# Reworked tail of the two-layer pipeline: new order of work, PSUM bank maps and residual buffer for the last two pairs

A Trainium2 kernel in raw Bass, reviewed for correctness before it was run.

## The reference

~~~python
import numpy as np
import jax
import jax.numpy as jnp
def _softmax(x, axis=-1):
    return jax.nn.softmax(x, axis=axis)
def _gelu(x):
    return jax.nn.gelu(x, approximate=True)
def _silu(x):
    return jax.nn.silu(x)
def _sigmoid(x):
    return jax.nn.sigmoid(x)
def _layernorm(x, axis=-1, eps=1e-05):
    m = jnp.mean(x, axis=axis, keepdims=True)
    v = jnp.var(x, axis=axis, keepdims=True)
    return (x - m) / jnp.sqrt(v + eps)
def _scatter_add(tgt, idx, src, axis=0):
    return tgt.at[idx].add(src)
def _segment_sum(src, seg, n):
    return jax.ops.segment_sum(src, seg, n)
kernel_name = 'mk_cond_seq_d2_seqx_r2_1e7950'
def setup_inputs(seed: int=0):
    np.random.seed(seed)
    _w = jnp.asarray
    def _rec_inputs():
        import jax
        import jax.numpy as jnp
        _rk = jax.random.key(seed)
        x = 7.22e-05 + 1 * jax.random.normal(jax.random.fold_in(_rk, 1), (32, 128, 512), jnp.float32)
        _lenS = 128 - jax.random.randint(jax.random.fold_in(_rk, 7), (32,), 0, max(1, 128 // 4) + 1, jnp.int32)
        _lenS2 = 128 - jax.random.randint(jax.random.fold_in(_rk, 8), (32,), 0, max(1, 128 // 4) + 1, jnp.int32)
        cond_2048 = 0.00386106 + 1.00199 * jax.random.normal(jax.random.fold_in(_rk, 11), (32, 1024), jnp.float32)
        _validS = jnp.arange(128)[None, :] < _lenS[:, None]
        _validS2 = jnp.arange(128)[None, :] < _lenS2[:, None]
        _causal = jnp.tril(jnp.ones((128, 128), dtype=bool))
        mask_BxS_ff1 = jnp.where(jnp.ones((32, 128), dtype=bool), 1.0, 0.0).astype(jnp.float32)
        mask_BxSx1_fk1 = jnp.where(jnp.ones((32, 128, 1), dtype=bool), 1.0, 0.0).astype(jnp.float32)
        return (x, cond_2048, mask_BxS_ff1, mask_BxSx1_fk1)
    x, cond_2048, mask_BxS_ff1, mask_BxSx1_fk1 = _rec_inputs()
    def _L0_cond_setup():
        import jax, jax.numpy as jnp
        import numpy as np
        B, T, D, H, TE = (8, 512, 512, 16, 1024)
        LN_EPS = 1e-05
        def layer_norm(x, w, b):
            m = jnp.mean(x, axis=-1, keepdims=True)
            v = jnp.var(x, axis=-1, keepdims=True)
            return (x - m) / jnp.sqrt(v + LN_EPS) * w + b
        key = jax.random.key(seed)
        ks = jax.random.split(key, 8)
        s = lambda k, sh: jax.random.normal(k, sh, jnp.float32) * 0.02
        return dict(x=jax.random.normal(ks[0], (B, T, D), jnp.float32), emb=jax.random.normal(ks[1], (B, TE), jnp.float32), src_mask=jnp.ones((B, T), jnp.float32), norm_w=jnp.ones((D,), jnp.float32), norm_b=jnp.zeros((D,), jnp.float32), q_w=s(ks[2], (D, D)), q_b=jnp.zeros((D,), jnp.float32), k_w=s(ks[3], (D, D)), k_b=jnp.zeros((D,), jnp.float32), v_w=s(ks[4], (D, D)), v_b=jnp.zeros((D,), jnp.float32), emb_w=s(ks[5], (TE, 2 * D)), emb_b=jnp.zeros((2 * D,), jnp.float32), sb_norm_w=jnp.ones((D,), jnp.float32), sb_norm_b=jnp.zeros((D,), jnp.float32), out_w=s(ks[6], (D, D)), out_b=jnp.zeros((D,), jnp.float32))
    _L0_cond_all = _L0_cond_setup()
    _L0_cond_in = {k: v for k, v in _L0_cond_all.items() if k in ('norm_w', 'norm_b', 'q_w', 'q_b', 'k_w', 'k_b', 'v_w', 'v_b', 'emb_w', 'emb_b', 'sb_norm_w', 'sb_norm_b', 'out_w', 'out_b')}
    del _L0_cond_all
    def _L1_cond_setup():
        import jax, jax.numpy as jnp
        import numpy as np
        B, T, D, H, TE = (4, 1024, 512, 8, 1024)
        EPS = 1e-05
        def _ln(x, w, b):
            m = jnp.mean(x, axis=-1, keepdims=True)
            v = jnp.mean((x - m) ** 2, axis=-1, keepdims=True)
            return (x - m) * jax.lax.rsqrt(v + EPS) * w + b
        key = jax.random.key(seed)
        ks = jax.random.split(key, 16)
        s = 0.02
        inp = {'x': jax.random.normal(ks[0], (B, T, D), jnp.float32), 'emb': jax.random.normal(ks[1], (B, TE), jnp.float32), 'src_mask': (jax.random.uniform(ks[2], (B, T, 1)) > 0.2).astype(jnp.float32), 'num_head': H, 'ln_w': jnp.ones((D,), jnp.float32), 'ln_b': jnp.zeros((D,), jnp.float32), 'Wq': jax.random.normal(ks[3], (D, D), jnp.float32) * s, 'bq': jnp.zeros((D,), jnp.float32), 'Wk': jax.random.normal(ks[4], (D, D), jnp.float32) * s, 'bk': jnp.zeros((D,), jnp.float32), 'Wv': jax.random.normal(ks[5], (D, D), jnp.float32) * s, 'bv': jnp.zeros((D,), jnp.float32), 'W_emb': jax.random.normal(ks[6], (TE, 2 * D), jnp.float32) * s, 'b_emb': jnp.zeros((2 * D,), jnp.float32), 'ln2_w': jnp.ones((D,), jnp.float32), 'ln2_b': jnp.zeros((D,), jnp.float32), 'W_out': jax.random.normal(ks[7], (D, D), jnp.float32) * s, 'b_out': jnp.zeros((D,), jnp.float32)}
        return inp
    _L1_cond_all = _L1_cond_setup()
    _L1_cond_in = {k: v for k, v in _L1_cond_all.items() if k in ('ln_w', 'ln_b', 'Wq', 'bq', 'Wk', 'bk', 'Wv', 'bv', 'W_emb', 'b_emb', 'ln2_w', 'ln2_b', 'W_out', 'b_out')}
    del _L1_cond_all
    return {'x': x, 'cond_2048': cond_2048, 'mask_BxS_ff1': mask_BxS_ff1, 'mask_BxSx1_fk1': mask_BxSx1_fk1, 'L0_cond_norm_w': _L0_cond_in['norm_w'], 'L0_cond_norm_b': _L0_cond_in['norm_b'], 'L0_cond_q_w': _L0_cond_in['q_w'], 'L0_cond_q_b': _L0_cond_in['q_b'], 'L0_cond_k_w': _L0_cond_in['k_w'], 'L0_cond_k_b': _L0_cond_in['k_b'], 'L0_cond_v_w': _L0_cond_in['v_w'], 'L0_cond_v_b': _L0_cond_in['v_b'], 'L0_cond_emb_w': _L0_cond_in['emb_w'], 'L0_cond_emb_b': _L0_cond_in['emb_b'], 'L0_cond_sb_norm_w': _L0_cond_in['sb_norm_w'], 'L0_cond_sb_norm_b': _L0_cond_in['sb_norm_b'], 'L0_cond_out_w': _L0_cond_in['out_w'], 'L0_cond_out_b': _L0_cond_in['out_b'], 'L1_cond_ln_w': _L1_cond_in['ln_w'], 'L1_cond_ln_b': _L1_cond_in['ln_b'], 'L1_cond_Wq': _L1_cond_in['Wq'], 'L1_cond_bq': _L1_cond_in['bq'], 'L1_cond_Wk': _L1_cond_in['Wk'], 'L1_cond_bk': _L1_cond_in['bk'], 'L1_cond_Wv': _L1_cond_in['Wv'], 'L1_cond_bv': _L1_cond_in['bv'], 'L1_cond_W_emb': _L1_cond_in['W_emb'], 'L1_cond_b_emb': _L1_cond_in['b_emb'], 'L1_cond_ln2_w': _L1_cond_in['ln2_w'], 'L1_cond_ln2_b': _L1_cond_in['ln2_b'], 'L1_cond_W_out': _L1_cond_in['W_out'], 'L1_cond_b_out': _L1_cond_in['b_out']}
def reference(x, cond_2048, mask_BxS_ff1, mask_BxSx1_fk1, L0_cond_norm_w, L0_cond_norm_b, L0_cond_q_w, L0_cond_q_b, L0_cond_k_w, L0_cond_k_b, L0_cond_v_w, L0_cond_v_b, L0_cond_emb_w, L0_cond_emb_b, L0_cond_sb_norm_w, L0_cond_sb_norm_b, L0_cond_out_w, L0_cond_out_b, L1_cond_ln_w, L1_cond_ln_b, L1_cond_Wq, L1_cond_bq, L1_cond_Wk, L1_cond_bk, L1_cond_Wv, L1_cond_bv, L1_cond_W_emb, L1_cond_b_emb, L1_cond_ln2_w, L1_cond_ln2_b, L1_cond_W_out, L1_cond_b_out):
    import jax
    import jax.numpy as jnp
    def _L0_cond_ref(x, emb, src_mask, norm_w, norm_b, q_w, q_b, k_w, k_b, v_w, v_b, emb_w, emb_b, sb_norm_w, sb_norm_b, out_w, out_b):
        import jax, jax.numpy as jnp
        import numpy as np
        B, T, D, H, TE = (8, 512, 512, 16, 1024)
        LN_EPS = 1e-05
        def layer_norm(x, w, b):
            m = jnp.mean(x, axis=-1, keepdims=True)
            v = jnp.var(x, axis=-1, keepdims=True)
            return (x - m) / jnp.sqrt(v + LN_EPS) * w + b
        Bx, Tx, Dx = x.shape
        xn = layer_norm(x, norm_w, norm_b)
        q = (xn @ q_w + q_b).reshape(Bx, Tx, H, -1)
        k = (xn @ k_w + k_b).reshape(Bx, Tx, H, -1)
        att = jnp.einsum('bnhl,bmhl->bnmh', q, k)
        mask = src_mask.reshape(Bx, 1, Tx, 1)
        att = att + (1.0 - mask) * -1000000.0
        att = jax.nn.softmax(att, axis=2)
        v = ((xn @ v_w + v_b) * src_mask[:, :, None]).reshape(Bx, Tx, H, -1)
        y = jnp.einsum('bnmh,bmhl->bnhl', att, v).reshape(Bx, Tx, Dx)
        e = jax.nn.silu(emb) @ emb_w + emb_b
        scale, shift = jnp.split(e[:, None, :], 2, axis=2)
        h = layer_norm(y, sb_norm_w, sb_norm_b) * (1.0 + scale) + shift
        h = jax.nn.silu(h) @ out_w + out_b
        return x + h
    def _L1_cond_ref(x, emb, src_mask, num_head, ln_w, ln_b, Wq, bq, Wk, bk, Wv, bv, W_emb, b_emb, ln2_w, ln2_b, W_out, b_out):
        import jax, jax.numpy as jnp
        import numpy as np
        B, T, D, H, TE = (4, 1024, 512, 8, 1024)
        EPS = 1e-05
        def _ln(x, w, b):
            m = jnp.mean(x, axis=-1, keepdims=True)
            v = jnp.mean((x - m) ** 2, axis=-1, keepdims=True)
            return (x - m) * jax.lax.rsqrt(v + EPS) * w + b
        b, t, d = x.shape
        h = num_head
        dh = d // h
        xn = _ln(x, ln_w, ln_b)
        q = xn @ Wq + bq
        k = xn @ Wk + bk + (1.0 - src_mask) * -1000000.0
        q = jax.nn.softmax(q.reshape(b, t, h, dh), axis=-1)
        k = jax.nn.softmax(k.reshape(b, t, h, dh), axis=1)
        v = ((xn @ Wv + bv) * src_mask).reshape(b, t, h, dh)
        att = jnp.einsum('bnhd,bnhl->bhdl', k, v)
        y = jnp.einsum('bnhd,bhdl->bnhl', q, att).reshape(b, t, d)
        emb_out = (jax.nn.silu(emb) @ W_emb + b_emb)[:, None, :]
        scale, shift = jnp.split(emb_out, 2, axis=2)
        hh = _ln(y, ln2_w, ln2_b) * (1.0 + scale) + shift
        hh = jax.nn.silu(hh) @ W_out + b_out
        return x + hh
    x = _L0_cond_ref(x, cond_2048, mask_BxS_ff1, L0_cond_norm_w, L0_cond_norm_b, L0_cond_q_w, L0_cond_q_b, L0_cond_k_w, L0_cond_k_b, L0_cond_v_w, L0_cond_v_b, L0_cond_emb_w, L0_cond_emb_b, L0_cond_sb_norm_w, L0_cond_sb_norm_b, L0_cond_out_w, L0_cond_out_b)
    x = _L1_cond_ref(x, cond_2048, mask_BxSx1_fk1, 8, L1_cond_ln_w, L1_cond_ln_b, L1_cond_Wq, L1_cond_bq, L1_cond_Wk, L1_cond_bk, L1_cond_Wv, L1_cond_bv, L1_cond_W_emb, L1_cond_b_emb, L1_cond_ln2_w, L1_cond_ln2_b, L1_cond_W_out, L1_cond_b_out)
    return x
_drawn_inputs = setup_inputs
def setup_inputs(seed=0):
    import zlib
    import numpy as np
    out = dict(_drawn_inputs(seed))
    spreads = {'L0_cond_norm_w': (1.0, 0.2),
     'L0_cond_norm_b': (0.0, 0.1),
     'L0_cond_q_b': (0.0, 0.1),
     'L0_cond_k_b': (0.0, 0.8),
     'L0_cond_v_b': (0.0, 0.1),
     'L0_cond_emb_b': (0.0, 0.1),
     'L0_cond_sb_norm_w': (1.0, 0.2),
     'L0_cond_sb_norm_b': (0.0, 0.1),
     'L0_cond_out_b': (0.0, 0.1),
     'L1_cond_ln_w': (1.0, 0.2),
     'L1_cond_ln_b': (0.0, 0.1),
     'L1_cond_bq': (0.0, 0.8),
     'L1_cond_bk': (0.0, 0.8),
     'L1_cond_bv': (0.0, 0.1),
     'L1_cond_b_emb': (0.0, 0.1),
     'L1_cond_ln2_w': (1.0, 0.2),
     'L1_cond_ln2_b': (0.0, 0.295),
     'L1_cond_b_out': (0.0, 0.1)}
    factors = {'L1_cond_Wq': 8.0, 'L1_cond_Wk': 8.0}
    for name, (base, spread) in spreads.items():
        noise = np.random.default_rng([zlib.crc32(name.encode()), seed]).standard_normal(out[name].shape)
        drawn = base * np.exp(spread * noise) if base else spread * noise
        out[name] = jnp.asarray(drawn.astype(out[name].dtype))
    for name, factor in factors.items():
        out[name] = (out[name] * factor).astype(out[name].dtype)
    return out
~~~

## The kernel before

This version passed the check below.

Parts that the change does not touch are left out, as marked.

~~~python
from contextlib import ExitStack
import concourse.bass as bass
from concourse import mybir
F32 = mybir.dt.float32
F32R = mybir.dt.float32r
ALU = mybir.AluOpType
ACT = mybir.ActivationFunctionType
AX = mybir.AxisListType
P = 128
GROUP = 2
EPS = 1e-5
MASKED = -1000000.0
class At:
    def __init__(self, reg, const):
        self.reg, self.const = reg, const
    def __add__(self, n):
        return At(self.reg, self.const + n)
    def value(self):
        return self.const if self.reg is None else self.reg + self.const
class Stage:
    always = None
    def __init__(self, sem, first=0):
# ... lines 23 to 31 left out
def build(nc, t, out):
    B, T, D = t["x"].shape
    TE = t["cond_2048"].shape[1]
    C = D // P
    KE = TE // P
    N = GROUP * P
    G = B // GROUP
    assert T == P and B % (2 * GROUP) == 0 and 4 * B == P
    layers = [
        dict(H=16, nw=t["L0_cond_norm_w"], nb=t["L0_cond_norm_b"],
             W=[t["L0_cond_q_w"], t["L0_cond_k_w"], t["L0_cond_v_w"], t["L0_cond_out_w"]],
# ... lines 43 to 45 left out
        dict(H=8, nw=t["L1_cond_ln_w"], nb=t["L1_cond_ln_b"],
             W=[t["L1_cond_Wq"], t["L1_cond_Wk"], t["L1_cond_Wv"], t["L1_cond_W_out"]],
# ... lines 48 to 54 left out
    WQ, WK, WV, WO = range(4)
    mask_bias = [nc.dram_tensor(f"mask_bias{l}", [B, P], F32, kind="Internal").ap() for l in range(2)]
    middle = nc.dram_tensor("between_layers", [B, T, D], F32, kind="Internal").ap()
    with ExitStack() as ctx:
        def sb(name, shape, dt=F32):
            return ctx.enter_context(nc.sbuf_tensor(name, shape, dt))
        def sem(name):
            return ctx.enter_context(nc.semaphore(name))
# ... lines 63 to 75 left out
        VALUE_BIAS, OUT_BIAS, QUERY_BIAS, NORM_ROWS = (0, 3), (1, 0), 2, ((2, 3), (4, 5))
# ... lines 77 to 85 left out
        x_in = sb("x_in", [P, 2, D])
        xn = sb("xn", [P, 2, D])
        stat = sb("stat", [P, 2, 2, 16])
        xt_hi = sb("xt_hi", [P, 2, C, N], F32R)
# ... lines 90 to 103 left out
        s_lo = sb("s_lo", [P, 2, D], F32R)
        x_res = sb("x_res", [P, 2, D])
        x_out = x_res
        spare = sb("spare", [P, D])
        q_tmp = spare
        halves = [room[:, r, :].rearrange("p (i c n) -> p i c n", i=2, c=C // 2) for r in range(4)]
        raw = [{j: [halves[1 + j][:, i] for i in range(2)] for j in (WQ, WK, WV)},
               {j: [halves[r][:, i] for i in range(2)] for j, r in ((WK, 1), (WV, 2), (WQ, 1), (WO, 3))}]
        raw[0][WO] = [q_t[:, 1, :].rearrange("p (c n) -> p c n", c=C // 2), v_s[:, 1]]
        cond_rows = v_s[0:B, 0].rearrange("p a b -> p (a b)")
        tanh_rows = z_s[0:B].rearrange("p a n -> p (a n)")
        silu_rows = yn[0:B].rearrange("p a n -> p (a n)")
        mask_rows = [z_a[0:B, l * P:(l + 1) * P] for l in range(2)]
        mask_tmp = [z_a[0:B, 2 * P:4 * P], th[0:B, 0:2 * P]]
        emb_rooms = room[:, 1:3, :].rearrange("p r (k n) -> p (r k) n", k=2)
        emb_prob = prob[:].rearrange("p a h n -> p (a h n)").rearrange("p (k n) -> p k n", k=4)
        emb_w = [[emb_prob[:, k] for k in range(4)] + [emb_rooms[:, k] for k in range(4)],
                 [emb_rooms[:, k % 4] for k in range(KE)]]
        emb_bias = [y_s, spare]
        emb_sum = [yn[:, 0, :], spare[:]]
        bank = [ctx.enter_context(nc.psum_tensor(f"bank{i}", [P, D], F32)) for i in range(8)]
        FIRST = dict(X=(0, 1), PT=(4, 5), Q=(6, 7), K=(0, 1), V=(3, 4), PV=(7, 7), Y=(2, 2), H=(6, 7), O=(5, 6))
        SECOND = dict(X=(0, 1), K=(6, 7), V=(0, 6), Q=(2, 4), KT=(2, 4), QT=(3, 3), KV=(4, 4), Y=(5, 1), H=(3, 7), O=(5, 1))
        MIXED = FIRST | dict(K=(6, 7), V=(0, 1), Q=(3, 4))
        LATE = dict(O=(5, 3))
        LATER = dict(O=(6, 3))
        DRAIN = SECOND | dict(V=(0, 6), Q=(2, 2), KT=(4, 5), QT=(1, 0), KV=(4, 5), Y=(2, 1), H=(0, 4), O=(5, 7))
        LAST_OUT = dict(O=(None, 1))
        k_exp = q_t
        q_exp = room[:, 0, :].rearrange("p (s b d) -> p s b d", s=2, b=GROUP)
        per_seq = prob[:].rearrange("p a h n -> p (a h n)").rearrange("p (j d) -> p j d", d=D)
        k_tok = [per_seq[:, b, :] for b in range(GROUP)]
        q_feat = [per_seq[:, GROUP + b, :] for b in range(GROUP)]
        kv_blocks = [per_seq[:, 2 * GROUP + b, :] for b in range(GROUP)]
        k_max = sb("k_max", [P, 2, 2 * GROUP])
        k_sum = sb("k_sum", [P, 2, 2, 2 * GROUP])
        k_rec = sb("k_rec", [P, 2, 2, 2 * GROUP])
        q_max = sb("q_max", [P, H1])
        q_sum = sb("q_sum", [P, H1])
        q_rec = sb("q_rec", [P, 2, GROUP, H1])
        rec0 = sb("rec0", [P, 2, H0])
        once = sem("once")
        consts = sem("consts")
        Stage.always = (consts, 1)
        cond_in, cond_act, cond_pe, cond_dve = (sem(f"cond_{n}") for n in ("in", "act", "pe", "dve"))
        mask_in, mask_cut, mask_saved, mask_pe, mask_ready = (
# ... lines 150 to 152 left out
        PARS = (16 * 6, 16 * 3)
# ... lines 154 to 156 left out
        EMB_SUMS = (2, 4, 5)
# ... lines 158 to 162 left out
        def stages(names, first=0):
            return {n: Stage(sem(n), first) for n in names.split()}
        s = stages("stats aggr rstd_a rstd_b neg_mean xn_centred xn_scaled xn_full xn_turned xt_high xt_low "
                   "ka_pe kb_pe ka_out kb_out v_pe v_add v_mask mask_now qk_pe pv "
                   "y_norm stats2 aggr2 rstd2_a rstd2_b neg_mean2 yn_full h_pe z_a_full z_full tanh_full s_full "
                   "s_high s_low o_pe o_out res_full y_pe")
        s |= stages("pa_pe pb_pe pa_out pb_out masked0 masked1 masked2 masked3 neg0 neg1 neg2 neg3 "
                    "exp0 exp1 exp2 exp3 rec pt_pe0 pt_pe1 pt_pe2 pt_pe3 pt_out0 pt_out1 pt_out2 pt_out3 pv_out")
        s |= stages("kt_pe kt_out qt_out att_out kmax0 kmax1 kexp0 kexp1 krec q_pe q_add qmax qsub qexp qsum qrec", B)
        for n in ("x_in_full", "res_in", "stored", "mask_row_in"):
            s[n] = [Stage(sem(f"{n}{b}")) for b in range(GROUP)]
# ... lines 174 to 193 left out
        LOOPS = ((1, G - 4), (G + 2, 2 * G - 3))
        LAST0 = At(None, B - 1)
        def sequence(dram, at):
            if at.reg is None:
                return dram[at.const]
# ... lines 199 to 208 left out
        def _(sp):
# ... lines 210 to 233 left out
            def load_x(l, n, b):
                if l == 1 and n.reg is None:
                    sp.wait_ge(*landed(s["stored"], n + (-B), b))
                if n.reg is not None or n.const >= GROUP:
                    sp.wait_ge(*done(s["xn_full"], n + (b - 2)))
                    sp.wait_ge(*done(s["stats"], n + (b - 2)))
                sp.dma_start(x_in[:, b, :], sequence(src[l], n + (b - B * l))).then_inc(s["x_in_full"][b].sem, 16)
            def load_front(l, n):
                for b in range(GROUP):
# ... lines 243 to 249 left out
            def load_mask_pair(f):
# ... lines 251 to 255 left out
                sp.dma_start(mask_pair[:], row.broadcast_to([P, N])).then_inc(s["mask_pair_in"].sem, 16)
            def load_back(l, k, b):
                sp.wait_ge(*landed(s["stored"], k + (-GROUP), b))
                sp.dma_start(x_res[:, b, :], sequence(src[l], k + (b - B * l))).then_inc(s["res_in"][b].sem, 16)
            def store(l, at, b, buf=x_out):
                sp.wait_ge(*done(s["o_out"], at))
                sp.dma_start(sequence(dst[l], at + (-B * l)), buf[:, b, :]).then_inc(s["stored"][b].sem, 16)
            def start():
                load_x(0, pair(0), 0)
# ... lines 265 to 295 left out
            def step0(i, n, f, k, late, slot):
# ... lines 297 to 308 left out
                if i == 0:
                    for j in range(4):
                        sp.wait_ge(emb_pe, KE + j + 1)
                        load_emb(1, (4 + j,))
                store(0, k, 0)
                if i == 0:
                    sp.wait_ge(emb_pe, 2 * KE)
# ... lines 316 to 325 left out
            def step_mixed(i, n, f, k, late, slot):
                load_front(1, n)
                load_back(0, k, 0)
                store(0, late, 1)
                load_back(0, k, 1)
                load_mask_pair(n)
                sp.wait_ge(*done(s["v_add"], LAST0))
                load_wide(1, WO, OUT_BIAS[1], out_in)
                sp.wait_ge(*done(s["pv"], LAST0))
                load_weight(1, WO)
                store(0, k, 0)
            def step1(i, n, f, k, late, slot):
                load_front(1, n)
                if i == G:
                    load_back(1, k, 0)
                    store(0, late, 1)
                else:
                    store(1, late + (-1), 0)
                    load_back(1, k, 0)
                    store(1, late, 1)
                load_back(1, k, 1)
                load_mask_pair(n)
            def drain(k, f):
                for b in range(GROUP):
                    store(1, k + (b - GROUP), b)
                    load_back(1, k, b)
                for at, buf in ((k, x_out), (f, x_in)):
                    for b in range(GROUP):
                        store(1, at + b, b, buf)
            start()
            steps(sp, step0, (0,))
            loop(sp, step0, *LOOPS[0])
            steps(sp, step0, (G - 3, G - 2))
            steps(sp, step_mixed, (G - 1,))
            steps(sp, step1, (G, G + 1))
            for b in range(GROUP):
                sp.wait_ge(*landed(s["stored"], pair(G - 1), b))
            loop(sp, step1, *LOOPS[1])
            drain(pair(2 * G - 2), pair(2 * G - 1))
            for b in range(GROUP):
                sp.wait_ge(*landed(s["stored"], pair(2 * G - 1), b))
        @block.gpsimd
        def _(pool):
            pool.memset(ident[:], 0.0).then_inc(once, 1)
            pool.wait_ge(once, 1)
# ... lines 371 to 373 left out
            pool.wait_ge(once, 3)
            pool.tensor_tensor(pick[:], ident[:, 0:2 * B], ident[:, 2 * B:4 * B], ALU.add).then_inc(consts, 1)
            def rsqrt(b, which, mv, a_in, rs, nm, at, dst_free):
                v = stat[:, which, b, :]
# ... lines 378 to 388 left out
            def norm1(l, n, b):
                pool.wait_ge(*landed(s["x_in_full"], n, b))
                mean, scale = rsqrt(b, 0, "aggr", "rstd_a", "rstd_b", "neg_mean", n + b, "xn_turned")
                w, bias = (wide[:, row, :] for row in NORM_ROWS[l])
                row = xn[:, b, :]
                pool.wait_ge(*done(s["xn_centred"], n + (b - 1)))
                pool.nop(nofuse=True)
                pool.tensor_scalar(row, x_in[:, b, :], mean, scale, ALU.add, ALU.mult).then_inc(s["xn_centred"].sem, 1)
                pool.wait_ge(*done(s["xn_centred"], n + b))
                pool.wait_ge(*done(s["xn_scaled"], n + (b - 1)))
# ... lines 399 to 403 left out
                mean, scale = rsqrt(b, 1, "aggr2", "rstd2_a", "rstd2_b", "neg_mean2", k + b, "h_pe")
                pool.tensor_scalar(yn[:, b, :], y_s[:], mean, scale, ALU.add, ALU.mult).then_inc(s["yn_full"].sem, 1)
            def v_mask(f, slot, b):
                at = f + b
                now = mask_col[:, at.const:at.const + 1] if at.reg is None else mask_col[:, bass.ds(at.value(), 1)]
                pool.wait_ge(*done(s["v_mask"], at + (-1)))
                pool.tensor_copy(mask_now[:], now).then_inc(s["mask_now"].sem, 1)
                pool.wait_ge(*done(s["mask_now"], at))
                pool.wait_ge(*done(s["v_add"], at))
                pool.nop(nofuse=True)
                pool.tensor_scalar(v_s[:, slot, b, :], v_s[:, slot, b, :], mask_now[:], 1.0,
                                   ALU.mult, ALU.mult).then_inc(s["v_mask"].sem, 1)
            def add_shift(k, b):
                pool.wait_ge(*done(s["z_a_full"], k + b))
                pool.wait_ge(*done(s["s_full"], k + (b - 2)))
                pool.tensor_tensor(chunks(z_s[:, b, :]), chunks(z_a[:]), film_of(0, 1, k + b), ALU.add
                                   ).then_inc(s["z_full"].sem, 1)
            def residual(l, k, b, buf=x_res):
                if buf is x_res:
                    pool.wait_ge(*landed(s["res_in"], k, b))
                else:
                    pool.wait_ge(*done(s["xn_full"], k + b))
                    pool.wait_ge(*done(s["stats"], k + b))
                pool.tensor_tensor(buf[:, b, :], buf[:, b, :], wide[:, OUT_BIAS[l], :], ALU.add
                                   ).then_inc(s["res_full"].sem, 1)
            def start():
                rsqrt(0, 0, "aggr", "rstd_a", "rstd_b", "neg_mean", pair(0), "xn_turned")
                pool.wait_ge(norm_in[0], 16 * 2)
                norm1(0, pair(0), 1)
                for b in range(GROUP):
                    norm1(0, pair(1), b)
                pool.wait_ge(mask_ready, 1)
                for b in range(GROUP):
                    v_mask(pair(0), 0, b)
            def step0(i, n, f, k, late, slot):
                if i == G - 2:
                    pool.wait_ge(norm_in[1], 16 * 2)
                norm1(1 if i in (G - 2, G - 1) else 0, n, 0)
                if i == 0:
                    pool.wait_ge(par_in[0], PARS[0])
                residual(0, k, 0)
                norm1(1 if i in (G - 2, G - 1) else 0, n, 1)
                norm2(k, 0)
                residual(0, k, 1)
                v_mask(f, slot, 0)
                if i == 0:
# ... lines 450 to 452 left out
                v_mask(f, slot, 1)
                if i == G - 1:
                    for g in range(2):
                        pool.wait_ge(*done(s[f"pt_pe{g}"], LAST0))
                    pool.memset(per_seq[:, 2 * GROUP:3 * GROUP, :], 0.0).then_inc(zeroed, 1)
                add_shift(k, 1)
            def step1(i, n, f, k, late, slot):
                norm1(1, n, 0)
                norm1(1, n, 1)
                norm2(k, 0)
                v_mask(f, slot, 0)
                norm2(k, 1)
                if i == G:
                    pool.wait_ge(out_in, 16)
                residual(1, k, 0)
                residual(1, k, 1)
                v_mask(f, slot, 1)
            def drain(k, f):
                residual(1, k, 0)
                norm2(k, 0)
                v_mask(f, 1, 0)
                norm2(k, 1)
                residual(1, k, 1)
                v_mask(f, 1, 1)
                residual(1, f, 0, x_in)
                residual(1, f, 1, x_in)
                norm2(f, 0)
                norm2(f, 1)
            pool.wait_ge(consts, 1)
            start()
            steps(pool, step0, (0,))
            loop(pool, step0, *LOOPS[0])
            steps(pool, step0, (G - 3, G - 2, G - 1))
            steps(pool, step1, (G, G + 1))
            loop(pool, step1, *LOOPS[1])
            drain(pair(2 * G - 2), pair(2 * G - 1))
        @block.scalar
        def _(act):
            act.wait_ge(consts, 1)
            def high_part(l, j, some=range(C)):
                act.wait_ge(w_in[l][j], 32)
                if l == 1:
                    act.wait_ge(*done(s[{WK: "pb_pe", WV: "kb_pe", WQ: "v_pe", WO: "o_pe"}[j]], LAST0))
                for c in some:
                    a = raw[l][j][c // 2][:, c % 2]
                    act.activation(hi[l][j][:, c], a, ACT.Copy, scale=0.5 if j == WO else 1.0).then_inc(w_high[l][j], 1)
            def xt_high(n, slot, b):
                act.wait_ge(*done(s["xn_turned"], n + b))
                act.activation(xt_hi[:, slot, :, b * P:(b + 1) * P], chunks(bank[FIRST["X"][b]][:]), ACT.Copy
                               ).then_inc(s["xt_high"].sem, 1)
# ... lines 503 to 534 left out
            def y_t_out(k, b):
                act.wait_ge(*done(s["pv"], k + b))
                act.wait_ge(*done(s["y_pe"], k + (b - 1)))
                act.activation(y_t[:], bank[FIRST["PV"][b]][:], ACT.Copy).then_inc(s["pv_out"].sem, 1)
            def film1(k, b, bk=SECOND):
                at = k + (b - B)
                act.wait_ge(*done(s["h_pe"], k + b))
# ... lines 542 to 547 left out
                last.then_inc(s["z_full"].sem, 1)
            def tanh(k, b):
                act.wait_ge(*done(s["z_full"], k + b))
                act.wait_ge(*done(s["s_low"], k + (b - 1)))
# ... lines 552 to 557 left out
            def k_exps(f, slot, pair):
# ... lines 559 to 564 left out
                last.then_inc(s[f"kexp{pair}"].sem, GROUP)
            def q_exps(f, slot, b):
                act.wait_ge(*done(s["qsub"], f + b))
                v = q_exp[:, slot, b, :]
                act.activation(v, v, ACT.Exp).then_inc(s["qexp"].sem, 1)
            def kt_out(k, b, bk=SECOND):
                act.wait_ge(*done(s["kt_pe"], k + b))
                act.wait_ge(*done(s["pv"], k + (b - GROUP)))
                act.activation(k_tok[b], bank[bk["KT"][b]][:], ACT.Copy).then_inc(s["kt_out"].sem, 1)
            def qt_out(k, b, bk=SECOND):
                act.wait_ge(*done(s["qk_pe"], k + b))
                act.wait_ge(*done(s["y_pe"], k + (b - GROUP)))
                act.activation(q_feat[b], bank[bk["QT"][b]][:], ACT.Copy).then_inc(s["qt_out"].sem, 1)
            def start():
                f = pair(0)
# ... lines 580 to 634 left out
            def step_mixed(i, n, f, k, late, slot):
# ... lines 636 to 660 left out
                k_exps(f, slot, 1)
                q_exps(f, slot, 0)
                q_exps(f, slot, 1)
            def step1(i, n, f, k, late, slot):
                kt_out(k, 0)
                if i == G:
                    tanh(late + (-1), 1)
                qt_out(k, 0)
                kt_out(k, 1)
                if i != G:
                    q_exps(k, 1 - slot, 1)
                s_high(late + (-1), 1)
                qt_out(k, 1)
                k_exps(f, slot, 0)
                k_exps(f, slot, 1)
                if i == G:
                    high_part(1, WO)
                    act.wait_ge(film_dve, 6)
                film1(k, 0)
                tanh(k, 0)
                q_exps(f, slot, 0)
                s_high(k, 0)
                film1(k, 1)
                xt_high(n, 1 - slot, 0)
                xt_high(n, 1 - slot, 1)
                tanh(k, 1)
            def drain(k, f):
                kt_out(k, 0)
                qt_out(k, 0)
                kt_out(k, 1)
                q_exps(k, 0, 1)
                s_high(k + (-GROUP), 1)
                qt_out(k, 1)
                k_exps(f, 1, 0)
                k_exps(f, 1, 1)
                q_exps(f, 1, 0)
                film1(k, 0)
                tanh(k, 0)
                kt_out(f, 0, DRAIN)
                kt_out(f, 1, DRAIN)
                s_high(k, 0)
                film1(k, 1)
                qt_out(f, 0, DRAIN)
                tanh(k, 1)
                q_exps(f, 1, 1)
                qt_out(f, 1, DRAIN)
                s_high(k, 1)
                for b in range(GROUP):
                    film1(f, b, DRAIN)
                    tanh(f, b)
                    s_high(f, b)
            start()
            steps(act, step0, (0,))
            loop(act, step0, *LOOPS[0])
            steps(act, step0, (G - 3, G - 2))
            steps(act, step_mixed, (G - 1,))
            steps(act, step1, (G, G + 1))
            loop(act, step1, *LOOPS[1])
            drain(pair(2 * G - 2), pair(2 * G - 1))
        @block.vector
        def _(dve):
            dve.wait_ge(consts, 1)
            def cut_mask(l):
                a, b = (mask_tmp[l][:, i * P:(i + 1) * P] for i in range(2))
# ... lines 725 to 801 left out
            def sums_inverse(k, b):
                for c in range(C):
                    dve.wait_ge(*done(s[f"exp{c}"], k + b))
                dve.reciprocal(rec0[:, b, :], row_sum[:, b, :]).then_inc(s["rec"].sem, 1)
            def v_add(l, bk, f, slot, b):
                dve.wait_ge(*done(s["v_pe"], f + b))
                dve.wait_ge(*done(s["pv"], f + (b - 2 * GROUP)))
                dve.tensor_tensor(v_s[:, slot, b, :], bank[bk["V"][b]][:], wide[:, VALUE_BIAS[l], :], ALU.add
                                  ).then_inc(s["v_add"].sem, 1)
            def y_norm(l, k, kslot, b, bk=SECOND):
                dve.wait_ge(*done(s["y_pe"], k + b))
                dve.wait_ge(*done(s["stats2"], k + (b - 1)))
# ... lines 814 to 821 left out
                dve.tensor_tensor(hv(y_s[:]), hv(yb[:]),
                                  rc.rearrange("p (h o) -> p h o", o=1).broadcast_to([P, h, D // h]),
                                  ALU.mult).then_inc(s["y_norm"].sem, 1)
                dve.wait_ge(*done(s["y_norm"], k + b))
                moments(1, b, y_s[:], "stats2", "aggr2", k + b)
            def film_scale(k, b):
                dve.wait_ge(*done(s["h_pe"], k + b))
                dve.wait_ge(*done(s["z_full"], k + (b - 1)))
                dve.tensor_tensor(chunks(z_a[:]), chunks(bank[FIRST["H"][b]][:]), film_of(0, 0, k + b),
                                  ALU.mult).then_inc(s["z_a_full"].sem, 1)
            def silu(k, b):
                dve.wait_ge(*done(s["tanh_full"], k + b))
                dve.wait_ge(*done(s["s_high"], k + (b - 1)))
                dve.wait_ge(*done(s["s_low"], k + (b - 1)))
                dve.scalar_tensor_tensor(out=s_s[:], in0=th[:], scalar=1.0, in1=z_s[:, b, :],
                                         op0=ALU.add, op1=ALU.mult).then_inc(s["s_full"].sem, 1)
            def s_low_part(k, b):
                dve.wait_ge(*done(s["s_high"], k + b))
                dve.wait_ge(*done(s["o_pe"], k + (b - 2)))
                dve.tensor_tensor(s_lo[:, b, :], s_s[:], s_hi[:, b, :].bitcast(F32), ALU.subtract
                                  ).then_inc(s["s_low"].sem, 1)
            def output(bk, at, b, buf=x_res):
                dve.wait_ge(*done(s["o_pe"], at + b))
                dve.wait_ge(*done(s["res_full"], at + b))
                dve.tensor_tensor(buf[:, b, :], bank[bk["O"][b]][:], buf[:, b, :], ALU.add
                                  ).then_inc(s["o_out"].sem, 1)
            def k_soft(f, slot, pair):
                if pair == 0:
                    dve.wait_ge(s["mask_pair_in"].sem, (f + (-B)).value() * (16 // GROUP) + 16)
# ... lines 851 to 874 left out
            def q_soft(f, slot, b):
# ... lines 876 to 881 left out
                dve.tensor_tensor(q_exp[:, slot, b, :].rearrange("p (h e) -> p h e", h=H1), qv,
                                  q_max[:].rearrange("p (h o) -> p h o", o=1).broadcast_to([P, H1, DH1]),
                                  ALU.subtract).then_inc(s["qsub"].sem, 1)
            def q_sums(f, slot, b):
                dve.wait_ge(*done(s["qexp"], f + b))
                dve.wait_ge(*done(s["qrec"], f + (b - 1)))
                dve.tensor_reduce(q_sum[:], q_exp[:, slot, b, :].rearrange("p (h e) -> p h e", h=H1), AX.X, ALU.add
                                  ).then_inc(s["qsum"].sem, 1)
                dve.wait_ge(*done(s["qsum"], f + b))
                dve.wait_ge(*done(s["y_norm"], f + (b - 2 * GROUP)))
                dve.reciprocal(q_rec[:, slot, b, :], q_sum[:]).then_inc(s["qrec"].sem, 1)
            def kv_out(k, kslot, b, bk=SECOND):
                dve.wait_ge(*done(s["pv"], k + b))
                dve.wait_ge(*done(s["y_pe"], k + (b - GROUP)))
# ... lines 896 to 975 left out
            def step_mixed(i, n, f, k, late, slot):
# ... lines 977 to 1004 left out
                q_soft(f, slot, 0)
                output(FIRST, k, 0)
                k_inverse(f, slot)
                q_add(MIXED, f, 1)
                q_soft(f, slot, 1)
            def step1(i, n, f, k, late, slot):
                if i == G:
                    film_scale(late + (-1), 1)
                    silu(late + (-1), 1)
                    s_low_part(late + (-1), 1)
                    dve.wait_ge(zeroed, 1)
                else:
                    output(SECOND, late + (-1), 0)
                stats1(n, 0)
                q_sums(k, 1 - slot, 0)
                q_sums(k, 1 - slot, 1)
                kv_out(k, 1 - slot, 0)
                k_soft(f, slot, 0)
                stats1(n, 1)
                output(LAST_OUT if i == G else SECOND, late + (-1), 1)
                k_soft(f, slot, 1)
                y_norm(1, k, 1 - slot, 0)
                kv_out(k, 1 - slot, 1)
                v_add(1, SECOND, f, slot, 0)
                y_norm(1, k, 1 - slot, 1)
                k_inverse(f, slot)
                if i == G:
                    low_part(1, WO)
                q_add(SECOND, f, 0)
                q_soft(f, slot, 0)
                silu(k, 0)
                v_add(1, SECOND, f, slot, 1)
                s_low_part(k, 0)
                q_add(SECOND, f, 1)
                xt_low(n, 1 - slot, 0)
                xt_low(n, 1 - slot, 1)
                q_soft(f, slot, 1)
                silu(k, 1)
                s_low_part(k, 1)
            def drain(k, f):
                output(LATE, k + (-GROUP), 0)
                q_sums(k, 0, 0)
                q_sums(k, 0, 1)
                kv_out(k, 0, 0)
                k_soft(f, 1, 0)
                k_soft(f, 1, 1)
                y_norm(1, k, 0, 0)
                kv_out(k, 0, 1)
                v_add(1, DRAIN, f, 1, 0)
                y_norm(1, k, 0, 1)
                k_inverse(f, 1)
                q_add(DRAIN, f, 0)
                q_soft(f, 1, 0)
                output(LATE, k + (-GROUP), 1)
                q_sums(f, 1, 0)
                v_add(1, DRAIN, f, 1, 1)
                silu(k, 0)
                s_low_part(k, 0)
                q_add(DRAIN, f, 1)
                q_soft(f, 1, 1)
                kv_out(f, 1, 0, DRAIN)
                kv_out(f, 1, 1, DRAIN)
                y_norm(1, f, 1, 0, DRAIN)
                silu(k, 1)
                s_low_part(k, 1)
                q_sums(f, 1, 1)
                y_norm(1, f, 1, 1, DRAIN)
                output(LATER, k, 0)
                silu(f, 0)
                s_low_part(f, 0)
                output(LATER, k, 1)
                silu(f, 1)
                s_low_part(f, 1)
                output(DRAIN, f, 0, x_in)
                output(DRAIN, f, 1, x_in)
            start()
            steps(dve, step0, (0,))
            loop(dve, step0, *LOOPS[0])
            steps(dve, step0, (G - 3, G - 2))
            steps(dve, step_mixed, (G - 1,))
            steps(dve, step1, (G, G + 1))
            loop(dve, step1, *LOOPS[1])
            drain(pair(2 * G - 2), pair(2 * G - 1))
        @block.tensor
        def _(pe):
            pe.wait_ge(consts, 1)
            before = {}
            def claim(b, *those):
                for sm, at in before.get(b, ()):
                    pe.wait_ge(*done(sm, at))
                before[b] = those
# ... lines 1096 to 1120 left out
            def turn(n, b):
                claim(FIRST["X"][b], (s["xt_low"], n + b))
                pe.wait_ge(*done(s["xn_full"], n + b))
                for c in range(C):
                    last = pe.transpose(bank[FIRST["X"][b]][:, c * P:(c + 1) * P], xn[:, b, c * P:(c + 1) * P], ident[:])
                last.then_inc(s["xn_turned"].sem, 1)
            def three(o, a_hi, a_lo, b_hi, b_lo, start, stop):
                pe.matmul(o, a_hi, b_hi, start=start, stop=False)
# ... lines 1129 to 1191 left out
            def y_rows(k, b):
# ... lines 1193 to 1197 left out
                last.then_inc(s["y_pe"].sem, 1)
            def turn_yn(l, k, b, bk=SECOND):
                to = (FIRST, bk)[l]["H"][b]
                claim(to, (s["z_full" if l else "z_a_full"], k + b))
# ... lines 1202 to 1204 left out
                last.then_inc(s["h_pe"].sem, 1)
            def output(l, bk, at, b):
                to = bk["O"][b]
                claim(to, (s["o_out"], at + b))
# ... lines 1209 to 1212 left out
                last.then_inc(s["o_pe"].sem, 1)
            def turn_k(k, kslot, b, bk=SECOND):
                to = bk["KT"][b]
                claim(to, (s["kt_out"], k + b))
# ... lines 1217 to 1221 left out
                last.then_inc(s["kt_pe"].sem, 1)
            def turn_q(k, kslot, b, bk=SECOND):
                to = bk["QT"][b]
                claim(to, (s["qt_out"], k + b))
# ... lines 1226 to 1228 left out
                last.then_inc(s["qk_pe"].sem, 1)
            def keys_values(k, kslot, b, bk=SECOND):
                to = bk["KV"][b]
                claim(to, (s["att_out"], k + b))
# ... lines 1233 to 1240 left out
                last.then_inc(s["pv"].sem, 1)
            def query(k, b, bk=SECOND):
                to = bk["Y"][b]
                claim(to, (s["y_norm"], k + b))
                pe.wait_ge(*done(s["att_out"], k + b))
                pe.wait_ge(*done(s["qt_out"], k + b))
                for c in range(C):
                    last = pe.matmul(bank[to][:, c * P:(c + 1) * P], q_feat[b][:, c * P:(c + 1) * P],
# ... lines 1249 to 1312 left out
            def step_mixed(i, n, f, k, late, slot):
# ... lines 1314 to 1334 left out
                queries1(MIXED, f, slot, 0)
                output(0, FIRST, k, 0)
                turn_yn(0, k, 1)
                queries1(MIXED, f, slot, 1)
            def step1(i, n, f, k, late, slot):
                turn_k(k, 1 - slot, 0)
                turn_q(k, 1 - slot, 0)
                turn_k(k, 1 - slot, 1)
                if i == G + 1:
                    need(1, WO)
                if i != G:
                    output(1, SECOND, late + (-1), 0)
                keys(1, f, slot, 0)
                turn_q(k, 1 - slot, 1)
                keys_values(k, 1 - slot, 0)
                if i == G:
                    output(0, LAST_OUT, late + (-1), 1)
                else:
                    output(1, SECOND, late + (-1), 1)
                keys(1, f, slot, 1)
                query(k, 0)
                keys_values(k, 1 - slot, 1)
                values(1, SECOND, f, slot, 0)
                query(k, 1)
                queries1(SECOND, f, slot, 0)
                turn_yn(1, k, 0)
                values(1, SECOND, f, slot, 1)
                queries1(SECOND, f, slot, 1)
                turn_yn(1, k, 1)
                turn(n, 0)
                turn(n, 1)
            def drain(k, f):
                turn_k(k, 0, 0)
                turn_q(k, 0, 0)
                turn_k(k, 0, 1)
                output(1, LATE, k + (-GROUP), 0)
                keys(1, f, 1, 0)
                turn_q(k, 0, 1)
                keys_values(k, 0, 0)
                keys(1, f, 1, 1)
                query(k, 0)
                keys_values(k, 0, 1)
                values(1, DRAIN, f, 1, 0)
                query(k, 1)
                queries1(DRAIN, f, 1, 0)
                output(1, LATE, k + (-GROUP), 1)
                values(1, DRAIN, f, 1, 1)
                turn_yn(1, k, 0)
                turn_k(f, 1, 0, DRAIN)
                turn_k(f, 1, 1, DRAIN)
                queries1(DRAIN, f, 1, 1)
                turn_yn(1, k, 1)
                turn_q(f, 1, 0, DRAIN)
                keys_values(f, 1, 0, DRAIN)
                keys_values(f, 1, 1, DRAIN)
                query(f, 0, DRAIN)
                turn_q(f, 1, 1, DRAIN)
                query(f, 1, DRAIN)
                output(1, LATER, k, 0)
                turn_yn(1, f, 0, DRAIN)
                output(1, LATER, k, 1)
                turn_yn(1, f, 1, DRAIN)
                output(1, DRAIN, f, 0)
                output(1, DRAIN, f, 1)
            start()
            steps(pe, step0, (0,))
            loop(pe, step0, *LOOPS[0], recount)
            steps(pe, step0, (G - 3, G - 2))
            steps(pe, step_mixed, (G - 1,))
            steps(pe, step1, (G, G + 1))
            loop(pe, step1, *LOOPS[1], recount)
            drain(pair(2 * G - 2), pair(2 * G - 1))
_OUT = ((32, 128, 512), 'float32')
def kernel(**inputs):
    import numpy as _np
    import concourse.bacc as _bacc
    from concourse import mybir as _mybir
    from concourse.bass_utils import run_bass_kernel_spmd as _run
    nc = _bacc.Bacc("TRN2", target_bir_lowering=False, num_devices=1)
    arrays, args = {}, {}
    for name, value in inputs.items():
        a = _np.ascontiguousarray(value)
        arrays[f"in_{name}_dram"] = a
        args[name] = nc.dram_tensor(f"in_{name}_dram", a.shape, _mybir.dt.from_np(a.dtype), kind="ExternalInput").ap()
    out = nc.dram_tensor("out_0_dram", _OUT[0], _mybir.dt.from_np(_np.dtype(_OUT[1])), kind="ExternalOutput").ap()
# ... lines 1420 to 1423 left out
~~~

## The change

The drain handles the last two pairs after the layer-1 loop. The change interleaves the last pair's attention more tightly with the previous pair's output work by giving `LATE`, `LATER` and `DRAIN` new PSUM banks and reordering the PE, ACT, DVE and Pool queues. The residual rows of pair `k` now go into the `xn` buffer, which is free once the last transposes have read it, so their load need not wait for pair `k - GROUP` to leave `x_res`. Pool also drops its own start-up wait on `consts`.

~~~diff
--- before.py
+++ after.py
@@ -124,11 +124,11 @@
         bank = [ctx.enter_context(nc.psum_tensor(f"bank{i}", [P, D], F32)) for i in range(8)]
         FIRST = dict(X=(0, 1), PT=(4, 5), Q=(6, 7), K=(0, 1), V=(3, 4), PV=(7, 7), Y=(2, 2), H=(6, 7), O=(5, 6))
         SECOND = dict(X=(0, 1), K=(6, 7), V=(0, 6), Q=(2, 4), KT=(2, 4), QT=(3, 3), KV=(4, 4), Y=(5, 1), H=(3, 7), O=(5, 1))
         MIXED = FIRST | dict(K=(6, 7), V=(0, 1), Q=(3, 4))
-        LATE = dict(O=(5, 3))
-        LATER = dict(O=(6, 3))
-        DRAIN = SECOND | dict(V=(0, 6), Q=(2, 2), KT=(4, 5), QT=(1, 0), KV=(4, 5), Y=(2, 1), H=(0, 4), O=(5, 7))
+        LATE = dict(O=(1, 2))
+        LATER = SECOND | dict(H=(5, 7), O=(5, 6))
+        DRAIN = SECOND | dict(V=(0, 3), Q=(2, 4), KT=(6, 7), QT=(2, 4), KV=(0, 3), Y=(6, 0), H=(3, 4), O=(7, 0))
         LAST_OUT = dict(O=(None, 1))
         k_exp = q_t
         q_exp = room[:, 0, :].rearrange("p (s b d) -> p s b d", s=2, b=GROUP)
         per_seq = prob[:].rearrange("p a h n -> p (a h n)").rearrange("p (j d) -> p j d", d=D)
@@ -346,11 +346,11 @@
                 load_back(1, k, 1)
                 load_mask_pair(n)
             def drain(k, f):
                 for b in range(GROUP):
-                    store(1, k + (b - GROUP), b)
-                    load_back(1, k, b)
-                for at, buf in ((k, x_out), (f, x_in)):
+                    sp.wait_ge(*done(s["xn_turned"], f + b))
+                    sp.dma_start(xn[:, b, :], sequence(middle, k + (b - B))).then_inc(s["res_in"][b].sem, 16)
+                for at, buf in ((k + (-GROUP), x_out), (k, xn), (f, x_in)):
                     for b in range(GROUP):
                         store(1, at + b, b, buf)
             start()
             steps(sp, step0, (0,))
@@ -418,9 +418,9 @@
                 pool.wait_ge(*done(s["s_full"], k + (b - 2)))
                 pool.tensor_tensor(chunks(z_s[:, b, :]), chunks(z_a[:]), film_of(0, 1, k + b), ALU.add
                                    ).then_inc(s["z_full"].sem, 1)
             def residual(l, k, b, buf=x_res):
-                if buf is x_res:
+                if buf is not x_in:
                     pool.wait_ge(*landed(s["res_in"], k, b))
                 else:
                     pool.wait_ge(*done(s["xn_full"], k + b))
                     pool.wait_ge(*done(s["stats"], k + b))
@@ -467,19 +467,18 @@
                 residual(1, k, 0)
                 residual(1, k, 1)
                 v_mask(f, slot, 1)
             def drain(k, f):
-                residual(1, k, 0)
                 norm2(k, 0)
                 v_mask(f, 1, 0)
                 norm2(k, 1)
-                residual(1, k, 1)
+                residual(1, k, 0, xn)
+                residual(1, k, 1, xn)
                 v_mask(f, 1, 1)
                 residual(1, f, 0, x_in)
                 residual(1, f, 1, x_in)
                 norm2(f, 0)
                 norm2(f, 1)
-            pool.wait_ge(consts, 1)
             start()
             steps(pool, step0, (0,))
             loop(pool, step0, *LOOPS[0])
             steps(pool, step0, (G - 3, G - 2, G - 1))
@@ -693,18 +692,18 @@
                 qt_out(k, 1)
                 k_exps(f, 1, 0)
                 k_exps(f, 1, 1)
                 q_exps(f, 1, 0)
-                film1(k, 0)
-                tanh(k, 0)
                 kt_out(f, 0, DRAIN)
                 kt_out(f, 1, DRAIN)
+                q_exps(f, 1, 1)
+                qt_out(f, 0, DRAIN)
+                film1(k, 0, LATER)
+                tanh(k, 0)
+                qt_out(f, 1, DRAIN)
                 s_high(k, 0)
-                film1(k, 1)
-                qt_out(f, 0, DRAIN)
+                film1(k, 1, LATER)
                 tanh(k, 1)
-                q_exps(f, 1, 1)
-                qt_out(f, 1, DRAIN)
                 s_high(k, 1)
                 for b in range(GROUP):
                     film1(f, b, DRAIN)
                     tanh(f, b)
@@ -1041,40 +1040,40 @@
                 q_soft(f, slot, 1)
                 silu(k, 1)
                 s_low_part(k, 1)
             def drain(k, f):
-                output(LATE, k + (-GROUP), 0)
                 q_sums(k, 0, 0)
                 q_sums(k, 0, 1)
+                k_soft(f, 1, 0)
                 kv_out(k, 0, 0)
-                k_soft(f, 1, 0)
                 k_soft(f, 1, 1)
                 y_norm(1, k, 0, 0)
                 kv_out(k, 0, 1)
                 v_add(1, DRAIN, f, 1, 0)
                 y_norm(1, k, 0, 1)
                 k_inverse(f, 1)
                 q_add(DRAIN, f, 0)
                 q_soft(f, 1, 0)
-                output(LATE, k + (-GROUP), 1)
+                v_add(1, DRAIN, f, 1, 1)
                 q_sums(f, 1, 0)
-                v_add(1, DRAIN, f, 1, 1)
-                silu(k, 0)
-                s_low_part(k, 0)
                 q_add(DRAIN, f, 1)
                 q_soft(f, 1, 1)
                 kv_out(f, 1, 0, DRAIN)
                 kv_out(f, 1, 1, DRAIN)
+                q_sums(f, 1, 1)
+                output(LATE, k + (-GROUP), 0)
+                silu(k, 0)
+                s_low_part(k, 0)
                 y_norm(1, f, 1, 0, DRAIN)
+                y_norm(1, f, 1, 1, DRAIN)
                 silu(k, 1)
+                output(LATE, k + (-GROUP), 1)
                 s_low_part(k, 1)
-                q_sums(f, 1, 1)
-                y_norm(1, f, 1, 1, DRAIN)
-                output(LATER, k, 0)
                 silu(f, 0)
+                output(LATER, k, 0, xn)
                 s_low_part(f, 0)
-                output(LATER, k, 1)
                 silu(f, 1)
+                output(LATER, k, 1, xn)
                 s_low_part(f, 1)
                 output(DRAIN, f, 0, x_in)
                 output(DRAIN, f, 1, x_in)
             start()
@@ -1366,9 +1365,8 @@
             def drain(k, f):
                 turn_k(k, 0, 0)
                 turn_q(k, 0, 0)
                 turn_k(k, 0, 1)
-                output(1, LATE, k + (-GROUP), 0)
                 keys(1, f, 1, 0)
                 turn_q(k, 0, 1)
                 keys_values(k, 0, 0)
                 keys(1, f, 1, 1)
@@ -1376,25 +1374,26 @@
                 keys_values(k, 0, 1)
                 values(1, DRAIN, f, 1, 0)
                 query(k, 1)
                 queries1(DRAIN, f, 1, 0)
-                output(1, LATE, k + (-GROUP), 1)
                 values(1, DRAIN, f, 1, 1)
-                turn_yn(1, k, 0)
                 turn_k(f, 1, 0, DRAIN)
                 turn_k(f, 1, 1, DRAIN)
                 queries1(DRAIN, f, 1, 1)
-                turn_yn(1, k, 1)
-                turn_q(f, 1, 0, DRAIN)
                 keys_values(f, 1, 0, DRAIN)
                 keys_values(f, 1, 1, DRAIN)
+                turn_yn(1, k, 0, LATER)
+                turn_q(f, 1, 0, DRAIN)
+                output(1, LATE, k + (-GROUP), 0)
+                turn_q(f, 1, 1, DRAIN)
                 query(f, 0, DRAIN)
-                turn_q(f, 1, 1, DRAIN)
+                turn_yn(1, k, 1, LATER)
                 query(f, 1, DRAIN)
+                output(1, LATE, k + (-GROUP), 1)
+                turn_yn(1, f, 0, DRAIN)
                 output(1, LATER, k, 0)
-                turn_yn(1, f, 0, DRAIN)
+                turn_yn(1, f, 1, DRAIN)
                 output(1, LATER, k, 1)
-                turn_yn(1, f, 1, DRAIN)
                 output(1, DRAIN, f, 0)
                 output(1, DRAIN, f, 1)
             start()
             steps(pe, step0, (0,))
~~~

## The check

The check is the build for the chip, then a run in the instruction-level simulator with its race detector on. The run must end, and the outputs must be finite and agree with the reference within bounds. The ways it can end:

A. it passes
B. a data race: two accesses to the same memory (SBUF, PSUM or DRAM) that nothing orders, a PSUM bank conflict among them
C. a semaphore race: a wait that different increments can meet, or an increment or clear that is not ordered with a wait and can change what the wait sees
D. deadlock or hang: instructions wait on each other for ever, whether the build finds the cycle, the simulator stops, or the run times out
E. NaN or inf turns up in an output or on the way
F. wrong values: finite, but they differ from the reference by more than the check allows
G. a read of memory that was never written or still holds another tile's data, or an access out of bounds
H. the build refuses the kernel: no space, an operand or instruction that the hardware rules do not allow, or a check of the builder such as low-precision accumulation
I. the chip stops the program with an error

## The review, before the run

With B=32 and GROUP=2, G=16. The drain has k = pair 30 and f = pair 31, and it still owes the output of pair 29. Below, 30.0 means pair 30 with b=0.

**Least trusted: the semaphore `res_in[b]`.** Every earlier load on it goes through `load_back`, which first waits for `landed(s["stored"], k + (-GROUP), b)`. A stored pair implies `o_out`, then `res_full`, then that Pool has passed its wait on `res_in`. So at most one DMA was ever in flight per `res_in[b]`, and each threshold had one possible source.

The drain replaces that wait with `sp.wait_ge(*done(s["xn_turned"], f + b))`, yet still increments `s["res_in"][b].sem`. The question is whether `xn_turned` of pair 31 follows Pool's wait for pair 29.
- Pool in `step1` at i=29 runs `norm1(1, n, 0)`, `norm1(1, n, 1)`, `norm2(k, 0)`, `v_mask(f, slot, 0)`, `norm2(k, 1)`, and only then `residual(1, k, 0)` and `residual(1, k, 1)`.
- PE runs `turn_yn(1, k, 1)` and then `turn(n, 0)`. These need `yn_full` of 29.1 and `xn_full` of pair 31, both produced before the residuals in Pool's order.
- The bank claims in `turn` wait on `v_add` of 30.0 (bank 0) and `y_norm` of 29.1 (bank 1). Neither depends on `res_full` of pair 29.
- SP's visible waits between the two loads are the `o_out` and `stored` waits of pair 28. None shows that the pair-29 load of b=1 has landed.

So the pair-30 DMA may be issued while Pool has not yet passed its pair-29 wait, and for b=1 nothing says the pair-29 DMA has landed. Pool waits for 30·16 = 480. The 29 earlier loads give 464, and the last 16 can come from pair 29, pair 30 or a mixture. The Trainium skill's DMA page says that DMAs from one issuer do not complete in order, and it asks for one semaphore per in-flight slot. In a typical run the older load lands first, so values are probably right. A detector that works from ordering can still object.

**Data in `xn`.** PE's read precedes the DMA through `xn_turned`. The DMA precedes Pool's add through `landed(s["res_in"], k, b)` (31·16). Pool precedes DVE through `res_full`, and DVE precedes the store through `o_out`. Safe. `x_res` keeps pair 29 until its store.

**DRAM `middle`.** SP waited for layer 0's stores, `pair(G - 1)`, before the second loop. Safe.

**`stored[b]`.** Three stores may overlap, but the only later wait is the total for pair 31, 32·16 = 512. Unambiguous.

**PSUM.** Every new bank goes through `claim`. Traced:
- bank 5: query 30.0, H 30.0, O 30.0;
- bank 6: keys, KT 31.0, query 31.0, O 30.1;
- bank 7: keys, KT 31.1, H 30.1, O 31.0;
- bank 0: V, KV, query 31.1, O 31.1;
- bank 3: V, KV, H 31.0;
- bank 4: Q, QT, H 31.1;
- bank 2: Q, QT, O 29.1;
- bank 1: query 30.1, O 29.0.

PE and its readers use the same map at each call; `LATER` now carries H for `film1` and `turn_yn`.

**Deadlock.** Merging the five queues gives a valid order. The tight spots: `output(1, LATE, k + (-GROUP), 0)` is issued before `s_low` of 30.0 needs it; `qt_out` 31.1 needs `turn_q`, which comes right after that `output` on PE, and `y_pe` of 30.1; `tanh` 30.1 follows `s_low` 30.0. `v_mask` 31.1 sits behind the `xn` residuals, which need only the new DMA. No cycle found.

**Counts.** In the drain `o_pe`, `o_out`, `h_pe`, `y_pe`, `pv` and `s_full` still advance in sequence order.

**Dropped `pool.wait_ge(consts, 1)`.** Pool makes those constants itself, and the visible later Pool code does not read `ident` or `pick`. `Stage.always` still covers early waits. Appears safe.

**Numerics and shapes.** The arithmetic is the same and `xn` slices match `x_res` slices.

A 26%, B 8%, C 55%, D 4%, E 1%, F 3%, G 1%, H 1%, I 1%.

Forecast: C.

## The result

The version failed with a semaphore race.

~~~text
SemaphoreRace: SP (I-513) increments semaphore 244:res_in1 from 480 to 496 and is not ordered after Pool (I-1570)'s wait for it >= 480, which can be met by SP (I-501) (incremented it to 480) and also by this update: on hardware the wait may pass after either.
~~~

## The repair

A later version passed the same check. Against the failing version:

~~~diff
--- before.py
+++ after.py
@@ -342,18 +342,19 @@
                 else:
                     store(1, late + (-1), 0)
                     load_back(1, k, 0)
                     store(1, late, 1)
                 load_back(1, k, 1)
                 load_mask_pair(n)
             def drain(k, f):
                 for b in range(GROUP):
                     sp.wait_ge(*done(s["xn_turned"], f + b))
+                    sp.wait_ge(*done(s["res_full"], k + (b - GROUP)))
                     sp.dma_start(xn[:, b, :], sequence(middle, k + (b - B))).then_inc(s["res_in"][b].sem, 16)
                 for at, buf in ((k + (-GROUP), x_out), (k, xn), (f, x_in)):
                     for b in range(GROUP):
                         store(1, at + b, b, buf)
             start()
             steps(sp, step0, (0,))
             loop(sp, step0, *LOOPS[0])
             steps(sp, step0, (G - 3, G - 2))
             steps(sp, step_mixed, (G - 1,))
~~~

## Why

**The fault.** The drain starts a new load on a semaphore that an earlier load and an earlier wait may still be using:

`sp.wait_ge(*done(s["xn_turned"], f + b))`
`sp.dma_start(xn[:, b, :], sequence(middle, k + (b - B))).then_inc(s["res_in"][b].sem, 16)`

The wait protects the buffer. PE must finish reading `xn` for the last pair before the DMA overwrites it. Nothing in the two lines protects the semaphore.

**The arithmetic.** With B = 32 and GROUP = 2, G is 16, and the drain runs with k = pair 30 and f = pair 31. Each pair up to pair 30 adds 16 to each `res_in[b]`. The load for pair 29 is therefore the thirtieth and lifts the semaphore from 464 to 480, which is the value that Pool's `residual` for pair 29 waits for. The drain's load is the thirty-first and lifts it from 480 to 496. The message agrees from 480 on: I-501 "incremented it to 480", I-513 goes "from 480 to 496", and I-1570 waits for ">= 480".

**Why nothing orders them.** In the last trip of `step1`, i = 29, Pool runs both `norm1` calls for pair 31, then `norm2(k, 0)`, `v_mask(f, slot, 0)` and `norm2(k, 1)`. Only after those does it reach `residual(1, k, 0)` and `residual(1, k, 1)`. PE's `turn(n, 0)` and `turn(n, 1)` need `xn_full` of pair 31. They stand behind `turn_yn(1, k, 1)`, whose input comes from `norm2(k, 1)`. All of that Pool work lies before the residuals. So `xn_turned` for pair 31 can be complete while Pool has not yet passed its wait for 480, and SP may then issue the next load. From that point the 16 missing counts of `res_in1` can come from either load.

In the version before, the drain used `load_back`, which waits on `landed(s["stored"], k + (-GROUP), b)`. A stored row implies `o_out`, hence `res_full`, hence that Pool had passed its wait. Moving the load to `xn` made that wait unnecessary for the data, and the semaphore's ordering went with it.

**The repair.** One line is added before the DMA:

`sp.wait_ge(*done(s["res_full"], k + (b - GROUP)))`

`res_full` for pair 29 is incremented by the `tensor_tensor` in `residual`, which Pool runs after its wait on `res_in`. Once SP sees it, that wait has passed, and it passed when only thirty loads had been issued, so the pair-29 rows had landed. This is a cure: at most one load per `res_in[b]` is in flight again. It is weaker than the old `stored` wait, so the load still need not wait for pair 29 to be added to its matmul result and stored. The `xn_turned` wait remains and still guards the `xn` buffer.

The repair touches nothing else. The new bank maps, the reordered queues, the `buf is not x_in` test and the dropped `pool.wait_ge(consts, 1)` have no part in this fault, since they all stay in a version that passed.

**Not settled.** The report names only `res_in1`. For `res_in0` the visible lines differ: after its pair-29 load SP issues the store of 28.1 and waits for that store before it goes on, while no such wait follows the pair-29 load on `res_in1`. No run shows Pool actually passing its wait too early.

## On a chip

It could do harm: the Trainium skill's page "DMA: Bandwidth & Descriptors" says that when two DMAs in flight share a semaphore, early completions of the second can fill the count before the first has landed, and that this was observed on trn2 in one test program. By the code, Pool would then add the output bias to `x_res` rows that had not all arrived, and the late rows would overwrite the sum, leaving wrong finite values. No chip run of this kernel is shown; the first load is issued earlier, so the bad case may be rare.

## The review in hindsight

The review was right, and its first section decided it. It asked what the old `load_back` wait had guaranteed beyond the buffer, found "at most one DMA was ever in flight per `res_in[b]`", and then tested whether `xn_turned` of pair 31 gives the same guarantee. Reading Pool's order in `step1` showed that the residuals come after all the Pool work that PE needs for `turn`. Its sum, "The 29 earlier loads give 464, and the last 16 can come from pair 29, pair 30 or a mixture", agrees with the tool, which reports that either load can meet the wait for 480.

The review's doubt holds for b=1, which the report names: there no wait of SP shows that the pair-29 load has landed. Its findings that the new banks, the deadlock order and the dropped `consts` wait were safe agree with the later version, which keeps all three and passes.

## What to carry to other kernels

When a load moves to another buffer and its wait is replaced, list what the old wait ordered: the bytes of the buffer, and also the count on the load's completion semaphore. Where a consumer waits for the count of one DMA, check that the issuer of the next DMA on that semaphore is ordered after that DMA's full count, or else after that wait, and after each such wait if there are several. A wait on a signal that the consumer's engine gives after that wait, as `res_full` does here, supplies the order; a wait that frees the destination need not.
